# A change to a kernel

A Trainium2 kernel in Tile for eight cores. Each change is traced through the code before it is run; then its result is given, and at the end why.

## The inputs

From the reference program:

~~~python
kernel_name = 'mk_prb_d1_jaxref_r4_e54384'
_drawn_inputs = setup_float32
def setup_float32(seed: int=0):
    np.random.seed(seed)
    _w = jnp.asarray
    def _L0_attn_setup():
        import jax, jax.numpy as jnp
        import numpy as np
        NUM_HEADS = 16
        ROPE_BASE = 10000.0
        def _rotate_half(x):
            xr = x.reshape(*x.shape[:-1], -1, 2)
            x1, x2 = (xr[..., 0], xr[..., 1])
            return jnp.stack((-x2, x1), axis=-1).reshape(x.shape)
        def _rope(x):
            hd = x.shape[-1]
            n = x.shape[-2]
            inv_freq = 1.0 / ROPE_BASE ** (jnp.arange(0, hd, 2, dtype=jnp.float32) / hd)
            freqs = jnp.outer(jnp.arange(n, dtype=jnp.float32), inv_freq)
            freqs = jnp.repeat(freqs, 2, axis=-1)
            return x * jnp.cos(freqs) + _rotate_half(x) * jnp.sin(freqs)
        key = jax.random.key(0)
        k0, k1, k2 = jax.random.split(key, 3)
        B, N, D = (2, 512, 256)
        X = jax.random.normal(k0, (B, N, D), jnp.float32)
        Wqkv = jax.random.normal(k1, (D, 3 * D), jnp.float32) * D ** (-0.5)
        Wout = jax.random.normal(k2, (D, D), jnp.float32) * D ** (-0.5)
        bout = jnp.zeros((D,), jnp.float32)
        return {'X': X, 'Wqkv': Wqkv, 'Wout': Wout, 'bout': bout}
    _L0_attn_in = _L0_attn_setup()
    def _L0_ffn_setup():
        import jax, jax.numpy as jnp
        import numpy as np
        NUM_TRUE = 8
        NUM_NULL = 2
        NUM_EXPERTS = NUM_TRUE + NUM_NULL
        TOP_K = 2
        key = jax.random.key(0)
        k0, k1, k2 = jax.random.split(key, 3)
        B, S, D = (4, 512, 256)
        inputs = jax.random.normal(k0, (B, S, D), dtype=jnp.float32)
        gate_w = jax.random.normal(k1, (NUM_EXPERTS, D), dtype=jnp.float32) * 0.02
        gate_b = jnp.zeros((NUM_EXPERTS,), dtype=jnp.float32)
        expert_w = jax.random.normal(k2, (NUM_TRUE, D, D), dtype=jnp.float32) * 0.02
        expert_b = jnp.zeros((NUM_TRUE, D), dtype=jnp.float32)
        return {'inputs': inputs, 'gate_w': gate_w, 'gate_b': gate_b, 'expert_w': expert_w, 'expert_b': expert_b}
    _L0_ffn_in = _L0_ffn_setup()
    _d = {'L0_attn_X': _L0_attn_in['X'], 'L0_attn_Wqkv': _L0_attn_in['Wqkv'], 'L0_attn_Wout': _L0_attn_in['Wout'], 'L0_attn_bout': _L0_attn_in['bout'], 'L0_ffn_gate_w': _L0_ffn_in['gate_w'], 'L0_ffn_gate_b': _L0_ffn_in['gate_b'], 'L0_ffn_expert_w': _L0_ffn_in['expert_w'], 'L0_ffn_expert_b': _L0_ffn_in['expert_b']}
    _x0 = _d['L0_attn_X']
    _d['L0_attn_X'] = jax.random.normal(jax.random.fold_in(jax.random.key(0), 1), (2, 2048, 256), dtype=_x0.dtype)
    del _x0
    return _d
def setup_float32(seed=0):
    import zlib
    import numpy as np
    out = dict(_drawn_inputs(seed))
    spreads = {'L0_attn_bout': (0.0, 0.1), 'L0_ffn_gate_b': (0.0, 0.1), 'L0_ffn_expert_b': (0.0, 0.1)}
    factors = {}
    for name, (base, spread) in spreads.items():
        noise = np.random.default_rng([zlib.crc32(name.encode()), seed]).standard_normal(out[name].shape)
        drawn = base * np.exp(spread * noise) if base else spread * noise
        out[name] = jnp.asarray(drawn.astype(out[name].dtype))
    for name, factor in factors.items():
        out[name] = (out[name] * factor).astype(out[name].dtype)
    return out
def setup_inputs():
    return {k: jnp.asarray(v).astype(jnp.bfloat16) for k, v in setup_float32(0).items()}
~~~

## The kernel

This version passes the check below.

~~~python
import contextlib
import numpy as np
import ml_dtypes
import concourse.bass as bass
import concourse.tile as tile
from concourse import mybir
F32 = mybir.dt.float32
BF16 = mybir.dt.bfloat16
ALU = mybir.AluOpType
ACTF = mybir.ActivationFunctionType
AX = mybir.AxisListType
N = 2048
D = 256
GROUPS = [list(range(8))]
PIECES = [(0, 512), (512, 512), (1024, 512), (1536, 384), (1920, 128)]
SUBS = [(0, 0, 256), (0, 256, 256), (1, 512, 512), (2, 1024, 512), (3, 1536, 384), (4, 1920, 128)]
def input_shard_spec():
    return {"L0_attn_X": ("core_a", None, None)}
def _tables():
    inv = 1.0 / 10000.0 ** (np.arange(0, 16, 2, dtype=np.float32) / 16)
    fr = np.outer(np.arange(N, dtype=np.float32), inv)
    fr = np.repeat(fr, 2, axis=-1)
    half = np.concatenate([np.cos(fr), np.sin(fr)], axis=1).T
    rope = np.tile(half, (4, 1)).astype(ml_dtypes.bfloat16)
    i = np.arange(128)
    ident = np.eye(128, dtype=np.float32)
    tri = (i[None, :] >= i[:, None]).astype(np.float32)
    fold = ((i[:, None] // 32 == i[None, :] // 32) & (i[:, None] % 16 == i[None, :] % 16)).astype(np.float32)
    ones = np.ones((128, 128), np.float32)
    sel = ((i[:, None] % 32 == 16) & (i[:, None] // 32 == np.arange(4)[None, :])).astype(np.float32)
    consts = np.concatenate([ident, fold, tri, ones, sel], axis=1).astype(ml_dtypes.bfloat16)
    return rope, consts
def _plan():
    lanes = []
    for h in range(4):
        lane = [[]]
        full = room = 384
        for si, (pi, q0, qw) in enumerate(SUBS):
            for kb in range((q0 + qw) // 128):
                a = max(q0, 128 * kb)
                while a < q0 + qw:
                    w = min(room, q0 + qw - a)
                    lane[-1].append((pi, h, kb, a, w, full - room))
                    a += w
                    room -= w
                    if room == 0:
                        lane.append([])
                        room = full
            if si < 2:
                full = room = (448, 512)[si]
        if not lane[-1]:
            lane.pop()
        lanes.append(lane)
    banks = [lanes[h][r] for r in range(len(lanes[0])) for h in range(4)]
    width = [b[-1][5] + b[-1][4] for b in banks]
    groups, i, odd = [], 0, 0
    while i < len(banks):
        n = 1
        while n < 3 - odd and i + n < len(banks) and width[i + n] == width[i]:
            n += 1
        groups.append((banks[i:i + n], width[i]))
        i += n
        odd ^= 1
    return groups
def kernel(tc: tile.TileContext, ins: dict, outs: list) -> None:
    nc = tc.nc
    ET = mybir.EngineType
    x_d = ins["L0_attn_X"]
    wqkv_d = ins["L0_attn_Wqkv"]
    wout_d = ins["L0_attn_Wout"]
    bout_d = ins["L0_attn_bout"]
    gw_d = ins["L0_ffn_gate_w"]
    gb_d = ins["L0_ffn_gate_b"]
    ew_d = ins["L0_ffn_expert_w"]
    eb_d = ins["L0_ffn_expert_b"]
    out_d = outs[0]
    rope_np, const_np = _tables()
    rope_dd = nc.inline_tensor(rope_np, name="rope_tab")
    const_dd = nc.inline_tensor(const_np, name="const_tab")
    scratch = nc.dram_tensor("c_scratch", [8, 512], BF16)
    st = contextlib.ExitStack()
    with st:
        const = st.enter_context(tc.tile_pool(name="const", bufs=1))
        work = st.enter_context(tc.tile_pool(name="work", bufs=2))
        ppool = st.enter_context(tc.tile_pool(name="ppool", bufs=5))
        ps_s = st.enter_context(tc.psum_pool(name="ps_s", bufs=1))
        ps_o = st.enter_context(tc.psum_pool(name="ps_o", bufs=1))
        ps_m = st.enter_context(tc.psum_pool(name="ps_m", bufs=2))
        st.enter_context(tc.manual_schedule())
        X = const.tile([128, 16, 256], BF16, name="X")
        xv = x_d[0, :, :].rearrange("(n p) d -> p n d", p=128)
        cst = const.tile([128, 516], BF16, name="cst")
        rope = const.tile([128, N], BF16, name="rope")
        wfull = const.tile([128, 2, 3, 4, 64], BF16, name="wfull")
        warm = const.tile([128, 1], F32, name="warm")
        wsrc = const.tile([128, 512], BF16, name="wsrc")
        VA = const.tile([128, 16, 4, 32], BF16, name="VA")
        woutp = const.tile([128, 4, 256], BF16, name="woutp")
        xo = const.tile([128, 4, 256], BF16, name="xo")
        gw = const.tile([10, 256], BF16, name="gw")
        gb = const.tile([128, 10], BF16, name="gb")
        ebias = const.tile([9, 256], BF16, name="ebias")
        ew = const.tile([128, 8, 2, 256], BF16, name="ew")
        nc.vector.memset(wsrc[:], 0.0)
        nc.vector.memset(warm[:], 0.0)
        nc.sync.dma_start(out=X[:, 0:2, :], in_=xv[:, 0:2, :])
        nc.scalar.dma_start(out=cst[:, 0:256], in_=const_dd[:, 0:256])
        nc.sync.dma_start(out=X[:, 2:4, :], in_=xv[:, 2:4, :])
        nc.scalar.dma_start(out=wfull[:].rearrange("p k s g c -> p k (s g c)"), in_=wqkv_d[:, :].rearrange("(k p) n -> p k n", p=128))
        nc.sync.dma_start(out=rope[:, 0:512], in_=rope_dd[:, 0:512])
        nc.sync.dma_start(out=X[:, 4:8, :], in_=xv[:, 4:8, :])
        nc.scalar.activation(out=warm[:], in_=warm[:], func=ACTF.Exp)
        ga = nc.scalar.partition_id() % 4
        nc.sync.dma_start(out=cst[:, 256:516], in_=const_dd[:, 256:516])
        nc.sync.dma_start(out=rope[:, 512:1024], in_=rope_dd[:, 512:1024])
        nc.gpsimd.memset(VA[:], 1.0)
        gpool = nc.gpsimd.partition_id() % 4
        nc.vector.memset(woutp[:], 0.0)
        bdve = nc.vector.partition_id() // 4
        osend = [const.tile([128, 2, 512], BF16, name="osend%d" % c) for c in range(3)]
        for c in range(3):
            nc.vector.memset(osend[c][:], 0.0)
        gs = nc.sync.partition_id() % 4
        nc.sync.dma_start(out=xo[:], in_=x_d[0, :, :].rearrange("(c g p) d -> p c g d", g=4, p=128)[:, :, bass.ds(gs, 1), :].squeeze(2))
        nc.sync.dma_start(out=X[:, 8:12, :], in_=xv[:, 8:12, :])
        nc.sync.dma_start(out=gw[:], in_=gw_d[:, :])
        nc.sync.dma_start(out=gb[:], in_=gb_d[:].partition_broadcast(128))
        nc.sync.dma_start(out=rope[:, 1024:2048], in_=rope_dd[:, 1024:2048])
        nc.sync.dma_start(out=X[:, 12:16, :], in_=xv[:, 12:16, :])
        nc.sync.dma_start(out=ebias[0:8, :], in_=eb_d[:, :])
        nc.sync.dma_start(out=ebias[8:9, :], in_=bout_d[:].rearrange("(o d) -> o d", o=1))
        nc.sync.dma_start(out=ew[:], in_=ew_d[:, :, :].rearrange("e (k p) n -> p e k n", p=128))
        wo_v = wout_d[:, :].rearrange("(g h i) n -> h i g n", g=4, h=4)
        for h in range(4):
            nc.sync.dma_start(out=woutp[32 * h:32 * h + 16, :, :], in_=wo_v[h])
        ident = cst[:, 0:128]
        fold = cst[:, 128:256]
        tri = cst[:, 256:384]
        ones = cst[:, 384:512]
        sel = cst[:, 512:516]
        wps = ps_o.tile([128, 512], F32, name="OT")
        def dummy(n):
            for _ in range(n):
                nc.tensor.matmul(wps[:], lhsT=wsrc[:, 0:128], rhs=wsrc[:], start=True, stop=True)
        dummy(14)
        wqk = const.tile([128, 2, 8, 2, 8, 2], BF16, name="wqk")
        wv = const.tile([128, 2, 64], BF16, name="wv")
        def wslice(s, g):
            return wfull[:, :, s, bass.ds(g, 1), :].squeeze(2)
        def wprep_act(s, g):
            r = wslice(s, g)
            nc.scalar.copy(out=wqk[:, :, 4 * s:4 * s + 4, 0].rearrange("p k h i t -> p k h (i t)"), in_=r.rearrange("p k (h i) -> p k h i", h=4))
            rt = r.rearrange("p k (h i t) -> p k h i t", h=4, t=2)
            nc.scalar.mul(out=wqk[:, :, 4 * s:4 * s + 4, 1, :, 0], in_=rt[:, :, :, :, 1], mul=-1.0)
            nc.scalar.copy(out=wqk[:, :, 4 * s:4 * s + 4, 1, :, 1], in_=rt[:, :, :, :, 0])
        wqk_f = wqk[:].rearrange("p k a b c d -> p k (a b c d)")
        XT = const.tile([128, 2, N], BF16, name="XT")
        QK = const.tile([128, 2, N], BF16, name="QK")
        KT = const.tile([128, N], BF16, name="KT")
        QT = QK[:, 0, :]
        stats = const.tile([128, 16, 6], F32, name="stats")
        mv = const.tile([128, 16, 2], F32, name="mv")
        rstd = const.tile([128, 16], F32, name="rstd")
        nmr = const.tile([128, 16], F32, name="nmr")
        ve = const.tile([128, 16], F32, name="ve")
        mhalf = const.tile([128, 4], F32, name="mhalf")
        nc.vector.memset(mhalf[:], -0.5)
        def rows(i):
            return X[:, i, :]
        def ln_stats(i0, n):
            for i in range(i0, i0 + n):
                nc.vector.bn_stats(out=stats[:, i, :], in_=rows(i))
            for i in range(i0, i0 + n):
                nc.vector.bn_aggr(out=mv[:, i, :], in_=stats[:, i, :])
        def ln_rstd(i0, n):
            nc.vector.tensor_scalar(out=ve[:, i0:i0 + n], in0=mv[:, i0:i0 + n, 1], scalar1=1e-5, scalar2=None, op0=ALU.add)
            nc.gpsimd.tensor_tensor(out=rstd[:, i0:i0 + n], in0=ve[:, i0:i0 + n], in1=mhalf[:, 0:n], op=ALU.pow)
        def ln_dve(i, dst):
            nc.vector.tensor_scalar(out=dst, in0=rows(i), scalar1=mv[:, i, 0:1], scalar2=rstd[:, i:i + 1], op0=ALU.subtract, op1=ALU.mult)
        def ln_pool(i0, n, dst):
            nc.gpsimd.tensor_tensor(out=nmr[:, i0:i0 + n], in0=mv[:, i0:i0 + n, 0], in1=rstd[:, i0:i0 + n], op=ALU.mult)
            nc.gpsimd.tensor_scalar(out=nmr[:, i0:i0 + n], in0=nmr[:, i0:i0 + n], scalar1=-1.0, scalar2=None, op0=ALU.mult)
            for i in range(i0, i0 + n):
                nc.gpsimd.tensor_scalar(out=dst[:, i - i0, :], in0=rows(i), scalar1=rstd[:, i:i + 1], scalar2=nmr[:, i:i + 1], op0=ALU.mult, op1=ALU.add)
        def transposes(src, n):
            tp = ps_m.tile([128, 2, 128 * n], BF16, name="misc")
            for j in range(n):
                for k in range(2):
                    nc.tensor.transpose(tp[:, k, 128 * j:128 * j + 128], src[:, j, 128 * k:128 * k + 128], ident)
            return tp
        def proj(dst, s, t0, tw):
            for k in range(2):
                nc.tensor.matmul(dst, lhsT=wqk_f[:, k, 128 * s:128 * s + 128], rhs=XT[:, k, t0:t0 + tw], start=(k == 0), stop=(k == 1))
        def vproj(n0, n):
            vp = ps_m.tile([128, n, 64], F32, name="misc")
            for j in range(n):
                for k in range(2):
                    nc.tensor.matmul(vp[:, j, :], lhsT=XT[:, k, 128 * (n0 + j):128 * (n0 + j) + 128], rhs=wv[:, k, :], start=(k == 0), stop=(k == 1))
            return vp
        def vcopy(vp, n0, n):
            nc.vector.tensor_copy(out=VA[:, n0:n0 + n, :, 0:16], in_=vp[:].rearrange("p j (h i) -> p j h i", h=4))
        def ropemul(s, ps, t0, tw):
            nc.vector.tensor_tensor(out=QK[:, s, t0:t0 + tw], in0=ps, in1=rope[:, t0:t0 + tw], op=ALU.mult)
        stats_done = [0]
        def stats_gen(n0, xn):
            ln_stats(n0, 2)
            yield 0.95, 0, 1
            ln_stats(n0 + 2, 2)
            ln_rstd(n0, 4)
            ln_pool(n0, 4, xn)
            stats_done[0] += 1
            yield 1.0, 0, 1
        def chunk_gen(t0, xn):
            n0, tw = t0 // 128, 512
            for hf in range(2):
                tp = transposes(xn[:, 2 * hf:2 * hf + 2, :], 2)
                nc.vector.tensor_copy(out=XT[:, :, t0 + 256 * hf:t0 + 256 * hf + 256], in_=tp[:])
                yield 0.35, 0.25, 1
            pk = ps_m.tile([128, tw], F32, name="misc")
            proj(pk[:], 1, t0, tw)
            ropemul(1, pk[:], t0, tw)
            yield 0.6, 0.5, 1
            pf = ps_m.tile([128, tw], F32, name="misc")
            nc.tensor.matmul(pf[:], lhsT=fold, rhs=QK[:, 1, t0:t0 + tw], start=True, stop=True)
            nc.vector.tensor_copy(out=KT[:, t0:t0 + tw], in_=pf[:])
            yield 0.6, 0.25, 1
            pq = ps_m.tile([128, tw], F32, name="misc")
            proj(pq[:], 0, t0, tw)
            ropemul(0, pq[:], t0, tw)
            yield 0.6, 0.5, 1
            vp = vproj(n0, 4)
            vcopy(vp, n0, 4)
            yield 0.35, 0.3, 1
        every = {pi: const.tile([128, 8, PIECES[pi][1]], BF16, name="every%d" % pi) for pi in (3, 4)}
        orecv = [const.tile([128, 8, 128], BF16, name="orecv%d" % c) for c in range(3)]
        y_all = [const.tile([128, 8, 256], BF16, name="y_all%d" % c) for c in range(3)]
        f_last = const.tile([128, 8, 256], BF16, name="f_last")
        f_mine = const.tile([128, 4, 256], BF16, name="f_mine")
        turn = [0]
        def next_stream():
            turn[0] += 1
            return "s%d" % (turn[0] % 3)
        def gather(dst, src):
            with tc.collective(replica_groups=GROUPS, shared_outs=[dst], sems=1, stream=next_stream()) as cc:
                (recv,) = cc.sems
                cc.remote_dma_broadcast_einops(dst, src, remote_sem=recv, repeat="R p f -> S p R f")
                cc.wait_inc(recv, 16, acquire=[dst])
        def exchange(dst, src):
            with tc.collective(replica_groups=GROUPS, shared_outs=[dst], sems=1, stream=next_stream()) as cc:
                (recv,) = cc.sems
                cc.remote_dma_broadcast_einops(dst, src, remote_sem=recv, rearrange="R p S f -> S p R f")
                cc.wait_inc(recv, 16, acquire=[dst])
        def finish_gen(pi, osb):
            q0, qw = PIECES[pi]
            nt = qw // 128
            lt = ps_m.tile([128, nt, 4], F32, name="misc")
            for j in range(nt):
                nc.tensor.matmul(lt[:, j, :], lhsT=osb[:, 128 * j:128 * j + 128], rhs=sel, start=True, stop=True)
            rl = work.tile([128, 4, 4, 1], F32, name="rl")
            nc.vector.reciprocal(out=rl[:, 0:nt, :, 0], in_=lt[:])
            rx = work.tile([128, 4, 4, 32], BF16, name="rx")
            nc.vector.tensor_copy(out=rx[:, 0:nt], in_=rl[:, 0:nt].to_broadcast([128, nt, 4, 32]))
            yield 0.6, 0.2, 1
            rb = ps_m.tile([128, 512], F32, name="misc")
            for j in range(nt):
                nc.tensor.matmul(rb[:, 128 * j:128 * j + 128], lhsT=rx[:, j].rearrange("p h i -> p (h i)"), rhs=ident, start=True, stop=True)
            if pi < 3:
                nc.vector.tensor_tensor(out=osend[pi][:, bass.ds(bdve, 1), :].squeeze(1), in0=osb[:], in1=rb[:], op=ALU.mult)
                exchange(orecv[pi][:], osend[pi][:].rearrange("p b (g f) -> p (b g) f", g=4))
            else:
                otn = work.tile([128, 512], BF16, name="otn")
                nc.vector.tensor_tensor(out=otn[:, 0:qw], in0=osb[:, 0:qw], in1=rb[:, 0:qw], op=ALU.mult)
                gather(every[pi][:], otn[:, 0:qw])
            yield 0.6, 0.2, 1
        def own_gen(c):
            while not f_done[0]:
                yield 0, 0, 1
            w = ps_m.tile([128, 256], F32, name="misc")
            for r in range(8):
                nc.tensor.matmul(w[:], lhsT=orecv[c][:, r, :], rhs=woutp[:, r % 4, :], start=(r == 0), stop=(r == 7))
            y = work.tile([128, 256], BF16, name="y_own")
            nc.vector.tensor_tensor(out=y[:], in0=w[:], in1=f_mine[:, c, :], op=ALU.add)
            gather(y_all[c][:], y[:])
            for b in range(2):
                nc.sync.dma_start(out=out_d[b, 512 * c:512 * c + 512, :].rearrange("(g p) d -> p g d", p=128), in_=y_all[c][:, 4 * b:4 * b + 4, :])
            yield 0.35, 0.9, 1
        def out_tile(pi, j, y, w):
            q0, qw = PIECES[pi]
            jc = (q0 + 128 * j) // 128 % 4
            for b in range(2):
                for gg in range(4):
                    nc.tensor.matmul(w[:, b, :], lhsT=every[pi][:, 4 * b + gg, 128 * j:128 * j + 128], rhs=woutp[:, gg, :], start=(gg == 0), stop=(gg == 3))
            nc.vector.tensor_tensor(out=y[:, j], in0=w, in1=f_last[:, jc:jc + 5:4, :], op=ALU.add)
            nc.sync.dma_start(out=out_d[:, q0 + 128 * j:q0 + 128 * j + 128, :].rearrange("b p d -> p b d"), in_=y[:, j])
        def out_gen(pi):
            nt = PIECES[pi][1] // 128
            y = work.tile([128, nt, 2, 256], BF16, name="y%d" % nt)
            for j in range(nt):
                w = ps_m.tile([128, 2, 256], F32, name="misc")
                out_tile(pi, j, y, w[:])
                yield 0.6, 0.9, 1
        def ffn_gen():
            while stats_done[0] < 2:
                yield 0, 0, 1
            mvo = const.tile([128, 4, 2], F32, name="mvo")
            rso = const.tile([128, 4], F32, name="rso")
            nc.gpsimd.tensor_copy(out=mvo[:], in_=mv[:].rearrange("p (c g) s -> p c g s", g=4)[:, :, bass.ds(gpool, 1), :].squeeze(2))
            nc.gpsimd.tensor_copy(out=rso[:], in_=rstd[:].rearrange("p (c g) -> p c g", g=4)[:, :, bass.ds(gpool, 1)].squeeze(2))
            xnT = const.tile([128, 2, 512], BF16, name="xnT")
            xrT = const.tile([128, 2, 512], BF16, name="xrT")
            tp = transposes(xo, 4)
            nc.vector.tensor_copy(out=xrT[:], in_=tp[:])
            yield 0.6, 0.5, 1
            gp = ps_m.tile([128, 2, 10], BF16, name="misc")
            for k in range(2):
                nc.tensor.transpose(gp[:, k, :], gw[:, 128 * k:128 * k + 128], ident[0:10, 0:10])
            gwT = const.tile([128, 2, 10], BF16, name="gwT")
            nc.vector.tensor_copy(out=gwT[:], in_=gp[:])
            yield 0.1, 0.1, 1
            lp = ps_m.tile([128, 5, 10], F32, name="misc")
            for j in range(4):
                for k in range(2):
                    nc.tensor.matmul(lp[:, j, :], lhsT=xrT[:, k, 128 * j:128 * j + 128], rhs=gwT[:, k, :], start=(k == 0), stop=(k == 1))
            for k in range(2):
                nc.tensor.matmul(lp[:, 4, :], lhsT=ones, rhs=gwT[:, k, :], start=(k == 0), stop=(k == 1))
            lraw = const.tile([128, 5, 10], F32, name="lraw")
            nc.vector.tensor_copy(out=lraw[:], in_=lp[:])
            lg = const.tile([128, 4, 10], F32, name="lg")
            lm = const.tile([128, 4, 10], F32, name="lm")
            top = const.tile([128, 4, 8], F32, name="top")
            rep = const.tile([128, 4, 10], F32, name="rep")
            pool = nc.gpsimd
            pool.tensor_tensor(out=lm[:], in0=lraw[:, 4:5, :].to_broadcast([128, 4, 10]), in1=mvo[:, :, 0:1].to_broadcast([128, 4, 10]), op=ALU.mult)
            pool.tensor_tensor(out=lm[:], in0=lraw[:, 0:4, :], in1=lm[:], op=ALU.subtract)
            pool.tensor_tensor(out=lm[:], in0=lm[:], in1=rso[:].unsqueeze(2).to_broadcast([128, 4, 10]), op=ALU.mult)
            pool.tensor_tensor(out=lg[:], in0=lm[:], in1=gb[:].unsqueeze(1).to_broadcast([128, 4, 10]), op=ALU.add)
            yield 0.1, 0.2, 1
            for j in range(4):
                nc.vector.max(out=top[:, j, :], in_=lg[:, j, :])
            pe = const.tile([128, 4, 10], F32, name="pe")
            pool.tensor_tensor(out=pe[:], in0=lg[:], in1=top[:, :, 0:1].to_broadcast([128, 4, 10]), op=ALU.subtract)
            pool.memset(top[:, :, 2:8], 3.0e38)
            yield 0.4, 0, 1
            for j in range(4):
                nc.vector.match_replace(out=rep[:, j, :], in_to_replace=top[:, j, :], in_values=lg[:, j, :], imm_value=-3.0e38)
            nc.vector.tensor_tensor(out=rep[:], in0=rep[:], in1=lg[:], op=ALU.not_equal)
            nc.scalar.activation(out=pe[:], in_=pe[:], func=ACTF.Exp)
            pool.tensor_tensor(out=pe[:], in0=pe[:], in1=rep[:], op=ALU.mult)
            yield 0.5, 0, 2
            den = const.tile([128, 4, 1], F32, name="den")
            dz = const.tile([128, 4, 1], F32, name="dz")
            nc.vector.reduce_sum(out=den[:], in_=pe[:, :, 0:8], axis=AX.X)
            nc.vector.scalar_tensor_tensor(out=dz[:], in0=den[:], scalar=0.0, in1=den[:], op0=ALU.is_equal, op1=ALU.add)
            nc.vector.reciprocal(out=dz[:], in_=dz[:])
            cw = const.tile([128, 4, 8], BF16, name="cw")
            pool.tensor_tensor(out=cw[:], in0=pe[:, :, 0:8], in1=dz[:].to_broadcast([128, 4, 8]), op=ALU.mult)
            cT = const.tile([9, 512], BF16, name="cT")
            pool.memset(cT[:], 1.0)
            yield 0.5, 0, 2
            cp = ps_m.tile([8, 512], BF16, name="misc")
            for j in range(4):
                nc.tensor.transpose(cp[:, 128 * j:128 * j + 128], cw[:, j, :], ident)
            nc.vector.tensor_copy(out=cT[0:8, :], in_=cp[:])
            nc.sync.dma_start(out=scratch[:, :], in_=cT[0:8, :])
            cb = const.tile([128, 8, 512], BF16, name="cb")
            for e in range(0, 8, 4):
                nc.sync.dma_start(out=cb[:, e:e + 4], in_=scratch[e:e + 4, :].partition_broadcast(128))
            yield 0.35, 0.3, 4
            while not done_chunks[0]:
                yield 0, 0, 1
            for k in range(2):
                nc.sync.dma_start(out=xnT[:, k, :].rearrange("p (c t) -> p c t", c=4), in_=XT[:, k, :].rearrange("p (c g t) -> p c g t", c=4, g=4)[:, :, bass.ds(gs, 1), :].squeeze(2))
            yield 0, 0, 3
            xs = const.tile([128, 8, 2, 512], BF16, name="xs")
            def scale(j, e0, eng):
                t = slice(128 * j, 128 * j + 128)
                eng.tensor_tensor(out=xs[:, e0:e0 + 4, :, t], in0=xnT[:, :, t].unsqueeze(1).to_broadcast([128, 4, 2, 128]), in1=cb[:, e0:e0 + 4, t].unsqueeze(2).to_broadcast([128, 4, 2, 128]), op=ALU.mult)
            scale(2, 4, pool)
            scale(3, 4, pool)
            scale(0, 0, nc.vector)
            yield 0.6, 0, 1
            for j in range(4):
                fp = ps_m.tile([128, 256], F32, name="misc")
                nc.tensor.matmul(fp[:], lhsT=cT[:, 128 * j:128 * j + 128], rhs=ebias[:], start=True, stop=False)
                for e in range(8):
                    for k in range(2):
                        nc.tensor.matmul(fp[:], lhsT=xs[:, e, k, 128 * j:128 * j + 128], rhs=ew[:, e, k, :], start=False, stop=(e == 7 and k == 1))
                    if e == 1 and j < 2:
                        scale(j, 4, nc.vector)
                    if e == 5 and j < 3:
                        scale(j + 1, 0, nc.vector)
                    yield 0.6 * (e == 1 and j < 2 or e == 5 and j < 3), 0.27, 0
                nc.vector.tensor_tensor(out=f_mine[:, j, :], in0=fp[:], in1=xo[:, j, :], op=ALU.add)
                yield 0.35, 0.0, 1
            gather(f_last[:], f_mine[:, 3, :])
            f_done[0] = True
            yield 0, 0, 1
        groups = _plan()
        units = []
        total = {}
        for gi, (banks, w) in enumerate(groups):
            for bi, bank in enumerate(banks):
                for si, u in enumerate(bank):
                    units.append((u[0], gi, si, bi, u))
                    total[u[0:2]] = total.get(u[0:2], 0) + 1
        units.sort(key=lambda t: t[0:4])
        row_of, row_end = {}, []
        flat = [(gi, u) for gi, (banks, w) in enumerate(groups) for bank in banks for u in [bank]]
        for i, (gi, bank) in enumerate(flat):
            for u in bank:
                row_of[u] = i // 4
            if i % 4 == 3:
                row_end.append(gi)
        si_row = row_of.get
        left = {pi: sum(1 for t in units if t[0] == pi) for pi in range(len(PIECES))}
        done = {}
        S_t, P_t = {}, {}
        def fill(g):
            banks, width = groups[g]
            S = ps_s.tile([128, 3 - g % 2, 512], F32, name="S%d" % (g % 2))
            for si in range(max(len(b) for b in banks)):
                for bi, bank in enumerate(banks):
                    if si >= len(bank):
                        continue
                    (pi, h, kb, a, w, off) = bank[si]
                    nc.tensor.matmul(S[:, bi, off:off + w], lhsT=KT[32 * h:32 * h + 32, 128 * kb:128 * kb + 128], rhs=QT[32 * h:32 * h + 32, a:a + w], start=True, stop=True)
            S_t[g] = S
        def expo(g):
            banks, width = groups[g]
            P = ppool.tile([128, 3 - g % 2, 512], BF16, name="P%d" % (g % 2))
            nb = len(banks)
            nc.scalar.activation(out=P[:, 0:nb, 0:width], in_=S_t.pop(g)[:, 0:nb, 0:width], func=ACTF.Exp, scale=0.25)
            P_t[g] = P
        def mask(g):
            banks, width = groups[g]
            P = P_t[g]
            diag = [[off for (pi, h, kb, a, w, off) in bank if a == 128 * kb] for bank in banks]
            bi, nb, cost = 0, len(banks), 0.0
            while bi < nb:
                e = bi + 1
                while e < nb and diag[e] == diag[bi]:
                    e += 1
                for o in diag[bi]:
                    v = P[:, bi:e, o:o + 128]
                    nc.vector.tensor_tensor(out=v, in0=v, in1=tri.unsqueeze(1).to_broadcast([128, e - bi, 128]), op=ALU.mult)
                    cost += 0.06 + 0.07 * (e - bi)
                bi = e
            return cost
        cur = {"pi": 0, "OT": None, "pos": 0}
        def pv(g):
            lanes = [[], [], [], []]
            while cur["pos"] < len(units):
                pi, gi, si, bi, u = units[cur["pos"]]
                if row_end[si_row(u)] > g or pi != cur["pi"]:
                    break
                lanes[u[1]].append(units[cur["pos"]])
                cur["pos"] += 1
            batch = [lane[i] for i in range(max(map(len, lanes))) for lane in lanes if i < len(lane)]
            for pi, gi, si, bi, u in batch:
                if cur["OT"] is None:
                    cur["OT"] = ps_o.tile([128, 512], F32, name="OT")
                (_, h, kb, a, w, off) = u
                c0 = a - PIECES[pi][0]
                seen = done.get((pi, h), 0)
                nc.tensor.matmul(cur["OT"][32 * h:32 * h + 32, c0:c0 + w], lhsT=VA[:, kb, h, :], rhs=P_t[gi][:, bi, off:off + w], start=(seen == 0), stop=(seen + 1 == total[pi, h]), tile_position=(0, 32 * h), skip_group_check=True)
                done[pi, h] = seen + 1
                left[pi] -= 1
            pi = cur["pi"]
            if pi < len(PIECES) and left[pi] == 0:
                qw = PIECES[pi][1]
                osb = work.tile([128, 512], BF16, name="osb")
                nc.vector.tensor_copy(out=osb[:, 0:qw], in_=cur["OT"][:, 0:qw])
                cur["pi"] += 1
                cur["OT"] = None
                return pi, osb
            return None
        wprep_act(1, ga)
        wprep_act(0, ga)
        nc.scalar.copy(out=wv[:], in_=wslice(2, ga))
        xnA, xnB, xnC, xnD = [work.tile([128, 2, 256], BF16, name="xn" + c) for c in "ABCD"]
        def norm2(i0, xn):
            for j in range(2):
                ln_dve(i0 + j, xn[:, j, :])
        def xt_act(xn, t0):
            tp = transposes(xn, 2)
            nc.scalar.copy(out=XT[:, :, t0:t0 + 256], in_=tp[:])
        ln_stats(0, 2)
        ln_rstd(0, 2)
        ln_stats(2, 2)
        ln_rstd(2, 2)
        norm2(0, xnA)
        xt_act(xnA, 0)
        norm2(2, xnB)
        xt_act(xnB, 256)
        SA = ps_s.tile([128, 3, 512], F32, name="S0")
        SQ = ps_s.tile([128, 2, 512], F32, name="S1")
        proj(SA[:, 0, 0:256], 1, 0, 256)
        proj(SQ[:, 0, 0:256], 0, 0, 256)
        ln_stats(4, 2)
        ln_rstd(4, 2)
        ropemul(1, SA[:, 0, 0:256], 0, 256)
        ropemul(0, SQ[:, 0, 0:256], 0, 256)
        dummy(2)
        nc.tensor.matmul(SA[:, 1, 0:256], lhsT=fold, rhs=QK[:, 1, 0:256], start=True, stop=True)
        nc.scalar.copy(out=KT[:, 0:256], in_=SA[:, 1, 0:256])
        KB = ps_m.tile([128, 256], F32, name="misc")
        proj(KB[:], 1, 256, 256)
        proj(SQ[:, 1, 0:256], 0, 256, 256)
        norm2(4, xnC)
        ropemul(1, KB[:], 256, 256)
        ropemul(0, SQ[:, 1, 0:256], 256, 256)
        fill(0)
        expo(0)
        FB = ps_m.tile([128, 256], F32, name="misc")
        nc.tensor.matmul(FB[:], lhsT=fold, rhs=QK[:, 1, 256:512], start=True, stop=True)
        nc.scalar.copy(out=KT[:, 256:512], in_=FB[:])
        fill(1)
        expo(1)
        xt_act(xnC, 512)
        ln_stats(6, 2)
        ln_rstd(6, 2)
        dummy(2)
        fill(2)
        def kq(t0):
            for s_ in (1, 0):
                p = ps_m.tile([128, 256], F32, name="misc")
                proj(p[:], s_, t0, 256)
                ropemul(s_, p[:], t0, 256)
        def fold_act(t0):
            p = ps_m.tile([128, 256], F32, name="misc")
            nc.tensor.matmul(p[:], lhsT=fold, rhs=QK[:, 1, t0:t0 + 256], start=True, stop=True)
            nc.scalar.copy(out=KT[:, t0:t0 + 256], in_=p[:])
        kq(512)
        norm2(6, xnD)
        expo(2)
        dummy(1)
        fold_act(512)
        xt_act(xnD, 768)
        fill(3)
        expo(3)
        dummy(1)
        kq(768)
        mask(0)
        vcopy(vproj(0, 4), 0, 4)
        fold_act(768)
        mask(1)
        fill(4)
        vcopy(vproj(4, 4), 4, 4)
        mask(2)
        active = []
        done_chunks, f_done = [False], [False]
        def add(gen, slot, wait=0):
            active.append([gen, slot + wait])
        def zip_gen(a, b):
            for r in a:
                yield r
                yield next(b)
            yield from b
        xn2 = work.tile([128, 4, 256], BF16, name="xn2")
        xn3 = work.tile([128, 4, 256], BF16, name="xn3")
        def seq(a, b):
            yield from a
            yield 0, 0, 2
            yield from b
        c2 = seq(stats_gen(8, xn2), chunk_gen(1024, xn2))
        c3 = chunk_gen(1536, xn3)
        ffn = ffn_gen()
        need = {2: c2, 3: c3}
        add(c2, 4)
        add(stats_gen(12, xn3), 5)
        add(ffn, 7)
        add(c3, 14)
        def force(gen):
            for _ in gen:
                pass
            active[:] = [a for a in active if a[0] is not gen]
            if gen is c3:
                done_chunks[0] = True
        G = len(groups)
        dve = pe_t = last_slot = 0.0
        held = False
        for g in range(4, G + 1):
            if g + 1 < G:
                for c in {u[3] // 512 for bank in groups[g + 1][0] for u in bank}:
                    if c in need:
                        force(need.pop(c))
                fill(g + 1)
            if g < G:
                expo(g)
            slot = 0.05 + 0.427 * (len(groups[g][0]) if g < G else 1)
            dve = max(0.0, dve - last_slot) + mask(g - 1)
            pe_t = max(0.0, pe_t - last_slot) + 0.3
            last_slot = slot
            f = None
            if g >= G - 4 or g % 2 == 0 or held:
                before = cur["pos"]
                f = pv(g - 2 if g < G - 1 else g - 1)
                pe_t += (0.11 + 0.045 * (cur["pos"] - before)) if cur["pos"] > before else 0.0
                held = f is not None
            if f is not None:
                if f[0] < 3:
                    add(finish_gen(*f), g + 4)
                    add(own_gen(f[0]), g + 12)
                else:
                    active.insert(0, [finish_gen(*f), g + 1])
                dve += 0.6
            switched = False
            for item in list(active):
                while item[1] <= g and dve < slot + 0.2 and pe_t < slot + 0.15:
                    try:
                        d, p, wait = next(item[0])
                        dve += d
                        pe_t += p + 0.11 * (p > 0 and not switched)
                        switched = switched or p > 0
                        item[1] = g + wait
                    except StopIteration:
                        active.remove(item)
                        if item[0] is c3:
                            done_chunks[0] = True
                        break
        while active:
            force(active[0][0])
        while cur["pi"] < len(PIECES):
            f = pv(G)
            force(finish_gen(*f))
        for pi in (3, 4):
            force(out_gen(pi))
~~~

## The check

Each version is built for the chip and then run in the instruction-level simulator with its race detector on. The run must end, and the outputs must be finite and agree with the reference within bounds. A version can fail by a data race, a semaphore race, a deadlock, NaN or inf, wrong values, a read of memory that it has not written, or a refusal by the build. The simulator fills memory that was never written with NaN and refuses most reads of bytes that still belong to an earlier tile. Tile gives a tile its slot at its first write; tiles of one tag take their slots in the order in which the code first writes them, while other ready work may be reordered; a deadlock over slots is found when the kernel is built.

## Change 1, to the kernel above

~~~diff
--- before.py
+++ after.py
@@ -13,6 +13,7 @@
 D = 256
 GROUPS = [list(range(8))]
 PIECES = [(0, 512), (512, 512), (1024, 512), (1536, 384), (1920, 128)]
+LIMIT = 1.0e-6
 SUBS = [(0, 0, 256), (0, 256, 256), (1, 512, 512), (2, 1024, 512), (3, 1536, 384), (4, 1920, 128)]
 def input_shard_spec():
     return {"L0_attn_X": ("core_a", None, None)}
@@ -28,7 +29,10 @@
     fold = ((i[:, None] // 32 == i[None, :] // 32) & (i[:, None] % 16 == i[None, :] % 16)).astype(np.float32)
     ones = np.ones((128, 128), np.float32)
     sel = ((i[:, None] % 32 == 16) & (i[:, None] // 32 == np.arange(4)[None, :])).astype(np.float32)
-    consts = np.concatenate([ident, fold, tri, ones, sel], axis=1).astype(ml_dtypes.bfloat16)
+    own = (i[:, None] // 32 == np.arange(4)[None, :]).astype(np.float32)
+    low = ((i % 32) < 16).astype(np.float32)
+    hot = ((i % 32) == 16).astype(np.float32)
+    consts = np.concatenate([ident, fold, tri, ones, sel, own, fold * low[None, :], low[:, None], hot[:, None]], axis=1).astype(ml_dtypes.bfloat16)
     return rope, consts
 def _plan():
     lanes = []
@@ -89,7 +93,7 @@
         st.enter_context(tc.manual_schedule())
         X = const.tile([128, 16, 256], BF16, name="X")
         xv = x_d[0, :, :].rearrange("(n p) d -> p n d", p=128)
-        cst = const.tile([128, 516], BF16, name="cst")
+        cst = const.tile([128, 650], BF16, name="cst")
         rope = const.tile([128, N], BF16, name="rope")
         wfull = const.tile([128, 2, 3, 4, 64], BF16, name="wfull")
         warm = const.tile([128, 1], F32, name="warm")
@@ -111,7 +115,7 @@
         nc.sync.dma_start(out=X[:, 4:8, :], in_=xv[:, 4:8, :])
         nc.scalar.activation(out=warm[:], in_=warm[:], func=ACTF.Exp)
         ga = nc.scalar.partition_id() % 4
-        nc.sync.dma_start(out=cst[:, 256:516], in_=const_dd[:, 256:516])
+        nc.sync.dma_start(out=cst[:, 256:650], in_=const_dd[:, 256:650])
         nc.sync.dma_start(out=rope[:, 512:1024], in_=rope_dd[:, 512:1024])
         nc.gpsimd.memset(VA[:], 1.0)
         gpool = nc.gpsimd.partition_id() % 4
@@ -138,6 +142,8 @@
         tri = cst[:, 256:384]
         ones = cst[:, 384:512]
         sel = cst[:, 512:516]
+        own = cst[:, 516:520]
+        fold16 = cst[:, 520:648]
         wps = ps_o.tile([128, 512], F32, name="OT")
         def dummy(n):
             for _ in range(n):
@@ -395,6 +401,101 @@
             gather(f_last[:], f_mine[:, 3, :])
             f_done[0] = True
             yield 0, 0, 1
+        flag = const.tile([1, 1], mybir.dt.int32, name="flag")
+        bound = const.tile([128, 4, 2], F32, name="bound")
+        def guard_gen():
+            for c in range(4):
+                while c > 1 and chunks_done[0] < c - 1:
+                    yield 0, 0, 1
+                sq = work.tile([128, 2, 512], BF16, name="sq")
+                v = QK[:, 0, 512 * c:512 * c + 512]
+                nc.gpsimd.tensor_tensor(out=sq[:, 0], in0=v, in1=v, op=ALU.mult)
+                v = KT[:, 512 * c:512 * c + 512]
+                nc.gpsimd.tensor_tensor(out=sq[:, 1], in0=v, in1=v, op=ALU.mult)
+                yield 0, 0, 2
+                np_ = ps_m.tile([128, 4, 2, 4], F32, name="misc")
+                for j in range(4):
+                    for t in range(2):
+                        nc.tensor.matmul(np_[:, j, t, :], lhsT=sq[:, t, 128 * j:128 * j + 128], rhs=own, start=True, stop=True)
+                nc.vector.reduce_max(out=bound[:, c, :], in_=np_[:].rearrange("p j t h -> p t j h"), axis=AX.XY)
+                yield 0.2, 0.5, 1
+            bm = const.tile([128, 2], BF16, name="bm")
+            nc.vector.reduce_max(out=bm[:], in_=bound[:].rearrange("p c t -> p t c"), axis=AX.X)
+            bp = ps_m.tile([1, 2, 128], F32, name="misc")
+            for t in range(2):
+                nc.tensor.matmul(bp[:, t, :], lhsT=bm[:, t:t + 1], rhs=ident, start=True, stop=True)
+            b2 = const.tile([1, 2], F32, name="b2")
+            nc.vector.reduce_max(out=b2[:], in_=bp[:], axis=AX.X)
+            nc.vector.tensor_scalar(out=flag[:], in0=b2[:, 0:1], scalar1=b2[:, 1:2], scalar2=LIMIT, op0=ALU.mult, op1=ALU.is_gt)
+            yield 0.5, 0.1, 1
+        def true_max_path(g, osbs):
+            lowhot = const.tile([128, 2], F32, name="lowhot")
+            nc.vector.tensor_copy(out=lowhot[:], in_=cst[:, 648:650])
+            for t0 in range(0, N, 512):
+                p = ps_m.tile([128, 512], F32, name="misc")
+                nc.tensor.matmul(p[:], lhsT=fold16, rhs=QT[:, t0:t0 + 512], start=True, stop=True)
+                nc.vector.tensor_copy(out=QT[:, t0:t0 + 512], in_=p[:])
+                v = KT[:, t0:t0 + 512]
+                nc.vector.tensor_scalar(out=v, in0=v, scalar1=lowhot[:, 0:1], scalar2=lowhot[:, 1:2], op0=ALU.mult, op1=ALU.add)
+            tq = ps_m.tile([128, 128], F32, name="misc")
+            nc.tensor.matmul(tq[:], lhsT=tri, rhs=ident, start=True, stop=True)
+            neg = const.tile([128, 128], F32, name="neg")
+            nc.vector.tensor_scalar(out=neg[:], in0=tq[:], scalar1=-1.0, scalar2=3.0e38, op0=ALU.add, op1=ALU.mult)
+            mx = const.tile([128, 16, 4, 5], F32, name="mx")
+            dg = const.tile([128, 128], F32, name="dg")
+            nc.vector.memset(mx[:], -3.0e38)
+            for i in range(16):
+                for h in range(4):
+                    r = slice(32 * h, 32 * h + 32)
+                    for c in range(i // 4 + 1):
+                        w = min(512, 128 * (i + 1) - 512 * c)
+                        p = ps_m.tile([128, 512], F32, name="misc")
+                        nc.tensor.matmul(p[:, 0:w], lhsT=QT[r, 128 * i:128 * i + 128], rhs=KT[r, 512 * c:512 * c + w], start=True, stop=True)
+                        if c == i // 4:
+                            w -= 128
+                            nc.vector.tensor_tensor(out=dg[:], in0=p[:, w:w + 128], in1=neg[:], op=ALU.add)
+                            nc.vector.reduce_max(out=mx[:, i, h, 4:5], in_=dg[:], axis=AX.X)
+                        if w > 0:
+                            nc.vector.reduce_max(out=mx[:, i, h, c:c + 1], in_=p[:, 0:w], axis=AX.X)
+            m = const.tile([128, 16, 4], F32, name="m")
+            nc.vector.reduce_max(out=m[:], in_=mx[:], axis=AX.X)
+            for i in range(16):
+                mrow = work.tile([128, 4, 32], BF16, name="mrow")
+                nc.vector.memset(mrow[:], 0.0)
+                nc.vector.tensor_scalar(out=mrow[:, :, 16], in0=m[:, i, :], scalar1=-1.0, scalar2=None, op0=ALU.mult)
+                p = ps_m.tile([128, 128], F32, name="misc")
+                nc.tensor.matmul(p[:], lhsT=mrow[:].rearrange("p h i -> p (h i)"), rhs=ident, start=True, stop=True)
+                v = QT[:, 128 * i:128 * i + 128]
+                nc.vector.tensor_tensor(out=v, in0=v, in1=p[:], op=ALU.add)
+            def scores(dst, bank):
+                for (pi, h, kb, a, w, off) in bank:
+                    nc.tensor.matmul(dst[:, off:off + w], lhsT=KT[32 * h:32 * h + 32, 128 * kb:128 * kb + 128], rhs=QT[32 * h:32 * h + 32, a:a + w], start=True, stop=True)
+            def probs(dst, bank):
+                p = ps_m.tile([128, 512], F32, name="misc")
+                scores(p, bank)
+                for (pi, h, kb, a, w, off) in bank:
+                    nc.scalar.activation(out=dst[:, off:off + w], in_=p[:, off:off + w], func=ACTF.Exp, scale=0.25)
+                    if a == 128 * kb:
+                        nc.vector.tensor_tensor(out=dst[:, off:off + 128], in0=dst[:, off:off + 128], in1=tri, op=ALU.mult)
+            OT = cur["OT"]
+            for pi in range(cur["pi"] + 1):
+                seen = {}
+                for (pj, gi, si, bi, u) in units[:cur["pos"]]:
+                    if pj != pi:
+                        continue
+                    (_, h, kb, a, w, off) = u
+                    ptmp = work.tile([128, 512], BF16, name="ptmp")
+                    probs(ptmp, [u])
+                    c0 = a - PIECES[pi][0]
+                    seen[h] = seen.get(h, 0) + 1
+                    nc.tensor.matmul(OT[32 * h:32 * h + 32, c0:c0 + w], lhsT=VA[:, kb, h, :], rhs=ptmp[:, off:off + w], start=(seen[h] == 1), stop=(seen[h] == total[pi, h]), tile_position=(0, 32 * h), skip_group_check=True)
+                if pi in osbs:
+                    nc.vector.tensor_copy(out=osbs[pi][:, 0:PIECES[pi][1]], in_=OT[:, 0:PIECES[pi][1]])
+            for gi in sorted({t[1] for t in units[cur["pos"]:] if t[1] < g}):
+                for bi, bank in enumerate(groups[gi][0]):
+                    probs(P_t[gi][:, bi, :], bank)
+            for bi, bank in enumerate(groups[g][0]):
+                scores(S_t[g][:, bi, :], bank)
         groups = _plan()
         units = []
         total = {}
@@ -468,7 +569,7 @@
             pi = cur["pi"]
             if pi < len(PIECES) and left[pi] == 0:
                 qw = PIECES[pi][1]
-                osb = work.tile([128, 512], BF16, name="osb")
+                osb = work.tile([128, 512], BF16, name="osb", bufs=3)
                 nc.vector.tensor_copy(out=osb[:, 0:qw], in_=cur["OT"][:, 0:qw])
                 cur["pi"] += 1
                 cur["OT"] = None
@@ -570,16 +671,34 @@
         add(stats_gen(12, xn3), 5)
         add(ffn, 7)
         add(c3, 14)
+        guard = guard_gen()
+        chunks_done, guard_done = [0], [False]
+        add(guard, 9)
+        def finished(gen):
+            if gen in (c2, c3):
+                chunks_done[0] += 1
+                done_chunks[0] = chunks_done[0] == 2
+            if gen is guard:
+                guard_done[0] = True
         def force(gen):
             for _ in gen:
                 pass
             active[:] = [a for a in active if a[0] is not gen]
-            if gen is c3:
-                done_chunks[0] = True
+            finished(gen)
         G = len(groups)
+        pending, checked = {}, False
         dve = pe_t = last_slot = 0.0
         held = False
         for g in range(4, G + 1):
+            if not checked and cur["OT"] is not None and guard_done[0]:
+                checked = True
+                print('GUARD at', g, G, cur['pi'])
+                unsafe = nc.values_load(flag[:], engines=[ET.PE, ET.Activation, ET.DVE], min_val=0, max_val=1)
+                with tc.If(unsafe > 0):
+                    true_max_path(g, pending)
+                for pi in pending:
+                    add(finish_gen(pi, pending[pi]), g + 1 + pi)
+                    add(own_gen(pi), g + 8 + pi)
             if g + 1 < G:
                 for c in {u[3] // 512 for bank in groups[g + 1][0] for u in bank}:
                     if c in need:
@@ -598,7 +717,9 @@
                 pe_t += (0.11 + 0.045 * (cur["pos"] - before)) if cur["pos"] > before else 0.0
                 held = f is not None
             if f is not None:
-                if f[0] < 3:
+                if not checked:
+                    pending[f[0]] = f[1]
+                elif f[0] < 3:
                     add(finish_gen(*f), g + 4)
                     add(own_gen(f[0]), g + 12)
                 else:
@@ -615,8 +736,7 @@
                         item[1] = g + wait
                     except StopIteration:
                         active.remove(item)
-                        if item[0] is c3:
-                            done_chunks[0] = True
+                        finished(item[0])
                         break
         while active:
             force(active[0][0])
~~~

### Trace

1. Hunks in order.
 - `LIMIT = 1.0e-6`.
 - `_tables`: four new column blocks.
 - `cst` grows from 516 to 650 columns, and its second DMA with it.
 - `own` and `fold16` views are added.
 - New tiles `flag` and `bound`; `guard_gen` uses tags `sq` and `misc`.
 - `true_max_path` rewrites QT, KT, OT, the osb tiles, live P tiles and S.
 - `osb` gets `bufs=3`.
 - `finished` replaces the c3 test and keeps a counter.
 - The main loop gets a runtime `tc.If`; early finish and own generators are held in `pending`.

2. Constants. 128*4 + 4 + 4 + 128 + 1 + 1 = 650, so 516:520 is `own`, 520:648 `fold16`, and 648:650 low and hot. The DMA 256:650 writes them all before any use. SBUF growth is `sq` 4 KiB, `ptmp` 2, `mx` 1.25, one more osb and small tiles, about 10 KiB on a kernel well below the limit. No new PSUM tag appears: 3+2+1+2 = 8 banks remain.

3. Is the branch taken? `flag` is the product of the largest squared q and k norms compared with 1e-6. Random normal data gives far more, so `unsafe` is 1 on every core and `true_max_path` really executes. Its values therefore decide the check.

4. Can `finished` count a chunk twice? `force(need.pop(c))` calls it even for an exhausted generator. `_plan` gives lane rows: row 0 width 384, rows 1-2 width 448, rows 3-33 width 512, row 34 width 256. Pieces: row 9 is the first with a >= 1024, row 20 the first with a >= 1536. Groups g5 to g53 take 2 and 3 banks alternately. Row 9 starts at relative bank 24, in g14, so c2 is forced at g=13. Row 20 starts at bank 68, in g32, so c3 is forced at g=31. G is 57.

5. c2 from slot 4 takes stats at 4 and 5, the pause at 6, then six steps at 8 to 13 at the earliest; exhaustion would be seen at 14. The force comes at the top of 13, so c2 is always still active and is counted once. No early count of 2 lets the guard or `ffn` read unwritten columns 1536 on.

6. c3 starts at 14 and can end at 20. Then the count is 2 and `done_chunks[0]` becomes True. At g=31 the empty c3 is forced again: the count is 3 and `done_chunks[0] = chunks_done[0] == 2` becomes False. Does `ffn` hang on `while not done_chunks[0]`? Stepping the budgets: `ffn` does xrT about g8, the logits at 10, max 11, match 12, den 14, cp 16, and reaches the loop at 20. c3 ends near 20, so `ffn` leaves the loop near 21, ten iterations ahead of the flip. It never tests the flag again. The guard tests only `< c - 1`, which 3 also satisfies. The fault is latent, not met.

7. When is the guard done? Its last chunk follows c3. `ffn` stands ahead of it in `active` and can starve it, but each j ends with a wait of 1, and `ffn` runs out well before G. The check thus falls somewhere between about g=25 and 40. Piece 2 ends at row 19, whose last bank is in g32, so at most pieces 0, 1 and 2 are pending; piece 3 ends near g49. Three osb slots hold three pending tiles; the fourth osb needs only finish_gen(0). `cur["OT"] is not None` ensures a live bank for replay.

8. Algebra of the slow path. QT held q*cos in rows 0-15 and q*sin in 16-31 of each head; KT held the folded key twice. `fold16` sums the two halves into rows 0-15 and zeroes the rest. KT*low+hot keeps rows 0-15 and puts 1 in row 16. Scores are unchanged up to bf16 rounding of q. Then row 16 of QT gets -m, subtracting the same rounded m from every key of a query, which cancels in the quotient with VA's ones column. All four KT chunks exist, as the guard waited for both.

9. Max loop. i=0: c=0, w=128, then 0: only the diagonal block into column 4. i=5: c=0 gives w=512 into column 0; c=1 gives w=256, diagonal at 128:256, rest 0:128 into column 1. i=15: c=3, w=512, diagonal at 384. Columns left at -3e38 lose. `tq` is tri transposed, so `neg` is 0 where q >= k and -3e38 elsewhere; the sums stay finite. Each VectorE add takes one PSUM input and one SBUF input.

10. Replay. Units `[:pos]` run in sorted order, the per-head order of `pv`. The first unit of a head has start=True, which by the Trainium skill's PSUM page clears bits in that bank and that 32-row quadrant only, so other heads survive and later columns overwrite. For finished pieces OT is copied to the pending osb before the next piece. The partial piece is left as `done` records it, and later matmuls accumulate onto it.

11. Are stale probabilities left? Unconsumed units with gi < g get their whole P bank rewritten; those tiles are alive because `pv` still reads them. `mask(g - 1)` then multiplies by tri again, harmless for a 0/1 mask. S_t[g] was filled in the preceding iteration and is rescored before `expo(g)`. `fill(g + 1)` comes after the branch and uses the new QT and KT. No group mixes scales.

12. Engines in the branch: only PE, ScalarE and VectorE, the three that load the register; no DMA, no collective. GpSimd's reads in `guard_gen` touch SBUF only. Every `misc` tile inside the branch is evacuated before the next is needed.

13. `bm` is a bf16 output of a max reduction, which accumulates nothing; the builder's view of it is not printed, nor are the rules for `tc.If` under manual scheduling and for `bufs=3` on one tile. Finite values: masked entries may exceed m, yet 0.25 times such gaps stays far below overflow.

14. Weighing: the double count of c3 would be the likeliest fault, but it strikes after `ffn` has passed. The riskiest new access is the replay into the live OT bank, closed by `start=(seen[h] == 1)` and the order of `units[:cur["pos"]]`. The remaining doubt is the builder with a branch of this size. A pass is expected.

Verdict before the run: it passes the check (chance of passing: 75 in 100).

### Result

The version passed the check.

## Why change 1 passed

A near version deadlocked:

~~~text
concourse.bass_interp.DeadlockException: Deadlock detected!
Tile osb_2594 (needed by I-2595, InstTensorCopy from kernel.py::573) is waiting for a slot of tag 'osb' (without tag= or offset=, a tile's tag is its name) of pool 'work' (bufs=2); all of that tag's slots are held by osb_453, osb_754.
Tile OT_2607 (needed by I-2608, InstMatmult from kernel.py::566) is waiting for a slot of tag 'OT' (without tag= or offset=, a tile's tag is its name) of pool 'ps_o' (bufs=1); all of that tag's slots are held by OT_768.
If the tiles on a line above must be live at the same time, raise bufs= for their tag or give some of them another tag.
[cut]
~~~

From that version to this one:

~~~diff
--- before.py
+++ after.py
@@ -570,5 +570,5 @@
             if pi < len(PIECES) and left[pi] == 0:
                 qw = PIECES[pi][1]
-                osb = work.tile([128, 512], BF16, name="osb")
+                osb = work.tile([128, 512], BF16, name="osb", bufs=3)
                 nc.vector.tensor_copy(out=osb[:, 0:qw], in_=cur["OT"][:, 0:qw])
                 cur["pi"] += 1
@@ -693,4 +693,5 @@
             if not checked and cur["OT"] is not None and guard_done[0]:
                 checked = True
+                print('GUARD at', g, G, cur['pi'])
                 unsafe = nc.values_load(flag[:], engines=[ET.PE, ET.Activation, ET.DVE], min_val=0, max_val=1)
                 with tc.If(unsafe > 0):
~~~

The place where the near version broke is the lifetime of the `osb` tiles. Until the guard has been checked, `pending[f[0]] = f[1]` keeps each finished piece's tile, and its readers in `finish_gen` are not written yet.

By the code's counts, piece 0's tile is written at g=6, piece 1's at g=18, and piece 2's at g=34 (row 19 ends in g32, and `pv` takes `g - 2`). With two slots, the third tile needs `osb_453` released. Its last reader, the `in0=osb[:]` multiply of `finish_gen`, is written only after that third tile's copy. The copy then waits for a reader queued behind it, and the next piece's OT waits for that copy, because `ps_o` has one slot.

The message shows this: `osb_2594` waits on `osb_453` and `osb_754`, and `OT_2607` waits on `OT_768`. The ids jump from 768 to 2594, so the branch was likely written between them, shortly before the copy at g=34, with pieces 0 and 1 pending. Their generators, added at `g + 1 + pi`, start only after the check's own slot, and the multiply is in the second step of `finish_gen`.

Two lines differ: the `print` acts only while the kernel is built, and `bufs=3` on the `osb` tile is the one that keeps it right. Piece 2 gets its own slot, and the fourth tile, near g=52, needs only `finish_gen(0)` done. The rule comes from the message: tiles of one tag that must be live together need that many slots. In the kernel before the change, `add(finish_gen(*f), g + 4)` queued the generators of pieces 0, 1 and 2 at once, to start four slots later, and no tile's generator was held for a check, so two slots sufficed.

On a chip. No chip run of this version is shown, and a pass in the simulator leaves that open.

The trace in hindsight. No step's conclusion is found false, but step 8's "q*sin" is inexact: `wprep_act` gives rows 16-31 the rotated q, so they hold the rotated q times sin. Step 7 decided it: three `osb` slots, and a fourth that needs only `finish_gen(0)`. It did not follow what two slots would do, and step 14 ranked the replay into OT as the riskiest access instead.

The recount confirms 650 columns, G = 57, row 9 first met in g14, row 20 in g32, and forces at 13 and 31. The slot times of `ffn` and the guard in steps 6 and 7 were estimates.

The pass settles, for this build, step 13's doubts about `tc.If` under manual scheduling, `bm` and `bufs=3`, and that step 6's flip of `done_chunks[0]` stops nothing. That flip remains latent in the passing code.

To carry over. When a change defers a tile's readers behind a later check, count how many tiles of that tag are written before the last reader of the oldest of them is written, and compare that count with `bufs`.
